# A change to a kernel

A Trainium2 kernel in raw Bass. Each change is traced through the code before it is run; then its result is given, and at the end why.

## The inputs

From the reference program:

~~~python
kernel_name = 'mk_cond_resid_d1_seqx_r4_ac04f9'
~~~

The reference program's inputs, by name, type and shape:

~~~text
x: float32 [32, 64, 1024]
cond_512: float32 [32, 128]
L0_cond_weights: float32 [4, 64, 64, 3]
L0_cond_biases: float32 [4, 64]
L0_cond_mod_w: float32 [4, 64, 128]
L0_cond_mod_b: float32 [4, 64]
~~~

## The kernel

This version passes the check below. Parts that the changes do not touch are left out, as marked.

~~~python
from contextlib import ExitStack
import concourse.bass as bass
from concourse import mybir
F32 = mybir.dt.float32
ACT = mybir.ActivationFunctionType
ALU = mybir.AluOpType
AX_X = mybir.AxisListType.X
P = 128
BLUR = (1, 3, 3, 1)
BLURS = (1, 6, 15, 20, 15, 6, 1)
V_A0, V_B0, V_E1, V_E2, V_D3, V_SB1, V_SB2, NVEC = range(8)
W_S0, W_D3, W_C, W_E2, W_A0, NPV = range(6)
def modulated_conv_kernel(nc, x, cond, weights, biases, mod_w, mod_b, out):
    B, C, L = x.shape
    LAYERS, _, _, K = weights.shape
    STYLE = cond.shape[1]
    PAIRS = B // 2
    SCALE2 = 1.0 / (C * K * K)
    SCALE = float(SCALE2 ** 0.5)
    EPS = 1e-8
    BP = B + 2
    NR, NF, NH = 3, 5, 7
    EDGE = 3
    XW = L + 6
    NO, NE = 259, 260
    NM, NQ = 256, 128
    BASE = 506
    NX, NO_T, NW = 4, 7, 3
    ctx = ExitStack()
    with ctx:
        def sb(name, shape, dt=F32):
            return ctx.enter_context(nc.sbuf_tensor(name, shape, dt))
        def ps(name, shape):
            return ctx.enter_context(nc.psum_tensor(name, shape, F32))
        def sem(name):
            return ctx.enter_context(nc.semaphore(name))
        def bufs(make, name, n, *a):
            return [make(f"{name}{s}", *a) for s in range(n)]
# ... lines 39 to 47 left out
        style = sb("style", [P, LAYERS, B])
# ... lines 49 to 60 left out
        cid1 = sb("cid1", [C, 8, C])
        coef = sb("coef", [C, len(BLUR), 1])
        prod = sb("prod", [C, K, len(BLUR), C])
        F_st = sb("F_st", [P, NF, C])
        V_st = sb("V_st", [P, K, C])
        G_mv = sb("G_mv", [P, K, C])
        w0T = sb("w0T", [P, K, C])
        w2T = sb("w2T", [P, K, C])
# ... lines 69 to 71 left out
        z_st = sb("z_st", [P, 3, P])
        o_st = sb("o_st", [P, 3, C])
        xe = sb("xe", [C, 2, B, 8])
        xse = sb("xse", [C, 2, B, 8])
        x0e = sb("x0e", [P, 2, B, 7])
        ye = sb("ye", [P, 2, B, 6])
        ze = sb("ze", [P, 2, B, 5])
        yc = sb("yc", [P, B])
        zc = sb("zc", [P, B])
        oc = sb("oc", [P, B])
        oe = sb("oe", [C, B, 2, EDGE])
        oep = sb("oep", [P, PAIRS, 2, EDGE])
        xin = bufs(sb, "xin", NX, [P, XW])
        w0s = bufs(sb, "w0s", 2, [P, K, C])
        u = bufs(sb, "u", 2, [P, 2, 3, 260])
        uu = bufs(sb, "uu", 2, [P, 2, 2, NQ + 1])
        A_sb = sb("A_sb", [P, K + 1, C])
        R_sb = bufs(sb, "R_sb", 2, [P, NR, C])
        Hw = bufs(sb, "Hw", NW, [P, 2, NH + 5, C])
        t_sb = bufs(sb, "t_sb", 2, [P, 2, NQ])
        s_sb = bufs(sb, "s_sb", 2, [P, 2, NM])
        z_sb = bufs(sb, "z_sb", 2, [P, L])
        r_sb = sb("r_sb", [P, 2, 2, NM])
        ot = bufs(sb, "ot", NO_T, [P, L])
        p_m2 = ps("p_m2", [P, 2, 512])
        p_m13 = ps("p_m13", [P, 2, 2, 256])
        p_lo = ps("p_lo", [P, 2, 512])
        p_le = ps("p_le", [P, 2, 512])
        p_R, p_H, p_Ho = p_lo, p_le[:, 0], p_le[:, 1]
# ... lines 101 to 104 left out
        w_loaded = sem("w_loaded")
# ... lines 106 to 108 left out
        e_loaded = sem("e_loaded")
# ... lines 110 to 113 left out
        blur_step = sem("blur_step")
        copied = {n: sem(f"copied_{n}") for n in ("styleT", "wsumT", "w0T", "G_mv", "V_st", "F_st", "w2T", "o_st")}
        made = {n: sem(f"made_{n}") for n in ("cid", "bias", "wsum", "style2", "dt", "s0", "e2", "e1", "a0", "vec", "y_st", "z_st",
                                              "zc", "xse", "x0e", "ye", "ze", "yc", "c", "oe", "oep")}
        dve_step = sem("dve_step")
        act_step = sem("act_step")
        sqrt_done = sem("sqrt_done")
# ... lines 121 to 123 left out
        uo_made = sem("uo_made")
        ud_made = sem("ud_made")
        uu_made = sem("uu_made")
        A_made = sem("A_made")
        R_done = sem("R_done")
        R_evac = sem("R_evac")
        H_done = sem("H_done")
        H_evac = sem("H_evac")
        H_added = sem("H_added")
        H_sums1 = sem("H_sums1")
        H_sums = sem("H_sums")
        H_placed = bufs(sem, "H_placed", NW)
        H_crossed = sem("H_crossed")
        m2_done = sem("m2_done")
        m13_done = sem("m13_done")
        t_made = sem("t_made")
        s_made = sem("s_made")
        r_made = sem("r_made")
        z_made = sem("z_made")
        out_made = sem("out_made")
        edge_put = sem("edge_put")
        stored = bufs(sem, "stored", NO_T)
        def wait(eng, s, value):
            if value > 0:
                eng.wait_ge(s, value)
        def placed(p):
            return p // NW + (p % NW > 0)
        def col(v, n):
            return vec[:, v, n:n + 1]
        def pcol(v, p):
            return pvec[:, v, p:p + 1]
        block = ctx.enter_context(nc.Block())
        @block.gpsimd
        def _(pool):
# ... lines 158 to 161 left out
            for t in (z_st, xe, x0e, ye, ze, y_st):
                pool.memset(t[:], 0.0).then_inc(zeroed, 1)
            for j, v in enumerate(BLUR):
                pool.memset(coef[:, j], v / 4).then_inc(coef_made, 1)
            pool.wait_ge(made["s0"], 1)
            pool.wait_ge(e_loaded, 32)
            for side in range(2):
                pool.tensor_tensor(xse[:, side], xe[:, side],
                                   style[0:C, 0, :].unsqueeze(2).to_broadcast([C, B, 8]), ALU.mult)\
                    .then_inc(made["xse"], 1)
            pool.wait_ge(zeroed, 7)
            pool.wait_ge(copied["w2T"], 1)
            for dst, src in ((z_st[C:P, 0, 0:C], w2T[C:P, 0]), (z_st[0:C, 1, 0:C], w2T[0:C, 1]),
                             (z_st[0:C, 1, C:P], w2T[0:C, 0]), (z_st[C:P, 1, 0:C], w2T[C:P, 2]),
                             (z_st[C:P, 1, C:P], w2T[C:P, 1]), (z_st[0:C, 2, C:P], w2T[0:C, 2])):
                pool.tensor_copy(dst, src).then_inc(made["z_st"], 1)
            pool.wait_ge(t_made, 1)
            pool.wait_ge(w_loaded, 16)
            pool.wait_ge(coef_made, len(BLUR))
            n = len(BLUR)
            for k in range(K):
                pool.tensor_tensor(prod[:, k], wn[:, 1, :, k].unsqueeze(1).to_broadcast([C, n, C]),
                                   coef[:].to_broadcast([C, n, C]), ALU.mult).then_inc(blur_step, 1)
            for k in range(K):
                pool.wait_ge(blur_step, K + k)
                pool.tensor_tensor(y_st[0:C, k:k + n], y_st[0:C, k:k + n], prod[:, k], ALU.add).then_inc(blur_step, 1)
            pool.wait_ge(blur_step, 2 * K)
            pool.tensor_copy(y_st[C:P, 4:6], y_st[0:C, 2:4]).then_inc(made["y_st"], 1)
            pool.wait_ge(made["oep"], 2)
            for p in range(PAIRS):
                wait(pool, stored[p % NO_T], 16 * (p // NO_T))
                ends = ot[p % NO_T][:]
                ends = bass.AP(ends.tensor, ends.offset, [list(ends.ap[0]), [L - EDGE, 2], [1, EDGE]])
                pool.tensor_copy(ends, oep[:, p]).then_inc(edge_put, 1)
        @block.sync
        def _(sp):
            sp.dma_start(mwn[:], mod_w.rearrange("(t l) c s -> (l c) t s", t=2)).then_inc(mw_loaded, 16)
            sp.dma_start(wn[:], weights.rearrange("l o i k -> o l i k")).then_inc(w_loaded, 16)
            def load(p):
                wait(sp, le_done, p - NX + 1)
                wait(sp, out_made, p - NX + 1)
                sp.dma_start(xin[p % NX][:, 1:1 + L], x[2 * p:2 * p + 2].rearrange("a c l -> (a c) l"))\
                    .then_inc(x_loaded[p % NX], 16)
            def place_H(p):
                w = Hw[p % NW]
                sp.wait_ge(H_sums, 2 * (p + 1))
                sp.wait_ge(H_evac, p + 1)
                sp.dma_start(w[C:P, 1], w[0:C, 0]).then_inc(H_placed[p % NW], 16)
                sp.dma_start(w[0:C, 1], w[C:P, 0]).then_inc(H_placed[p % NW], 16)
            def store(p):
                if p < PAIRS - 1:
                    sp.wait_ge(out_made, p + 1)
                else:
                    sp.wait_ge(z_made, 2 * PAIRS)
                sp.wait_ge(edge_put, p + 1)
                sp.dma_start(out[2 * p:2 * p + 2].rearrange("a c l -> (a c) l"), ot[p % NO_T][:])\
                    .then_inc(stored[p % NO_T], 16)
            sp.wait_ge(padded, NX)
            for p in range(4):
                load(p)
            sp.wait_ge(zeroed, 3)
            sp.dma_start(xe[:, 0, :, 1:8], x[:, :, 0:7].rearrange("b c n -> c b n")).then_inc(e_loaded, 16)
            sp.dma_start(xe[:, 1, :, 0:7], x[:, :, L - 7:L].rearrange("b c n -> c b n")).then_inc(e_loaded, 16)
            place_H(1)
            for p in range(PAIRS):
                if p + 2 < PAIRS:
                    place_H(p + 2)
                if p + 4 < PAIRS:
                    load(p + 4)
                store(p)
            for s in range(NO_T):
                sp.wait_ge(stored[s], 16 * len(range(s, PAIRS, NO_T)))
        @block.tensor
        def _(pe):
            def taps_transposed(l, bank, c0):
                for k in range(K):
                    for h in range(2):
# ... lines 239 to 289 left out
            def layer0(p, bank, n, first, done):
                for k in range(K):
                    for s in range(2):
                        rows = slice(s * C, (s + 1) * C)
                        for h in range(2):
                            i0 = h * BASE + first + k
                            ins = pe.matmul(bank[h * C:(h + 1) * C, s, 0:n], w0s[p % 2][rows, k, :],
                                            xin[p % NX][rows, i0:i0 + 2 * n - 1:2], start=(k == 0),
                                            stop=(k == K - 1), skip_group_check=True)
                ins.then_inc(done, 1)
            def layer0_odd(p):
                pe.wait_ge(w0s_made, p + 1)
                pe.wait_ge(x_loaded[p % NX], 16 * (p // NX + 1))
                wait(pe, uo_made, p)
                if p > 0:
                    pe.wait_ge(R_evac, 2 * (p + 1))
                layer0(p, p_lo, NO, 1, lo_done)
            def layer0_even(p):
                wait(pe, ud_made, p)
                wait(pe, H_evac, min(p + 1, PAIRS))
                wait(pe, H_sums, 2 * min(p + 1, PAIRS))
                layer0(p, p_le, NE, 0, le_done)
            def compose_R(p):
                pe.wait_ge(A_made, p + 1)
                wait(pe, R_evac, 2 * p)
                pe.wait_ge(uo_made, max(p, 1))
                for b, (even, odd) in enumerate(((((0, 2), 0), ((1,), 0)),
                                                 (((1,), 1), ((0, 2), 0)),
                                                 (((0, 2), 1), ((1, 3), 1)))):
                    for s in range(2):
                        rows = slice(s * C, (s + 1) * C)
                        for h, (blocks, to) in enumerate((even, odd)):
                            ins = pe.matmul(p_R[h * C:(h + 1) * C, s, to * C:(to + len(blocks)) * C], V_st[rows, K - 1 - b, :],
                                            A_sb[rows, blocks[0]:blocks[-1] + 1:2, :], start=(b == 0),
                                            stop=(b == K - 1), skip_group_check=True)
                ins.then_inc(R_done, 1)
            def compose_H(p):
                wait(pe, H_evac, p)
                wait(pe, H_sums, 2 * p)
                pe.wait_ge(R_evac, 2 * (p + 1))
                pe.wait_ge(ud_made, max(p, 1))
                for c in range(NF):
                    for s in range(2):
                        ins = pe.matmul(p_H[s * C:(s + 1) * C, c * C:(c + NR) * C], F_st[0:C, c, :],
                                        R_sb[s][0:C, 0:NR].rearrange("p a c -> p (a c)"), start=(c == 0),
                                        stop=(c == NF - 1), skip_group_check=True)
                        if c < NF - 1:
                            pe.matmul(p_Ho[s * C:(s + 1) * C, (c + 1) * C:(c + NR) * C], F_st[C:P, c, :],
                                      R_sb[s][C:P, 0:NR - 1].rearrange("p a c -> p (a c)"), start=(c == 0),
                                      stop=(c == NF - 2), skip_group_check=True)
                ins.then_inc(H_done, 1)
            def tap(p, h, s, blk):
                return Hw[p % NW][h * C:(h + 1) * C, 0 if h == s else 1, blk, :]
            def product(p, bank, j, blocks):
                for k, blk in enumerate(blocks):
                    for s in range(2):
                        for h in range(2):
                            ins = pe.matmul(bank(h)[s * C:(s + 1) * C], tap(p, h, s, blk),
                                            u[p % 2][h * C:(h + 1) * C, s, j, k:k + NM], start=(k == 0),
                                            stop=(k == len(blocks) - 1), skip_group_check=True)
                return ins
            def product_2(p):
                if p == 0:
                    pe.wait_ge(H_crossed, 2)
                else:
                    pe.wait_ge(H_placed[p % NW], 32 * placed(p))
                pe.wait_ge(uo_made, p + 1)
                wait(pe, s_made, 2 * p)
                def part(c, blocks, moving):
                    for k, blk in enumerate(blocks):
                        for s in range(2):
                            for h in range(2):
                                ins = pe.matmul(p_m2[s * C:(s + 1) * C, h, c * NQ:(c + 1) * NQ], tap(p, h, s, blk),
                                                moving(s, slice(h * C, (h + 1) * C), k), start=(k == 0),
                                                stop=(k == len(blocks) - 1), skip_group_check=True)
                    return ins
                part(0, (10, 11), lambda s, rows, k: u[p % 2][rows, s, 1, 2 * k + 1:2 * k + 2 * NQ:2])
                pe.wait_ge(uu_made, p + 1)
                part(1, (7, 9), lambda s, rows, k: uu[p % 2][rows, s, 0, k:k + NQ])
                part(2, (8, 0), lambda s, rows, k: uu[p % 2][rows, s, 1, k:k + NQ]).then_inc(m2_done, 1)
            def product_1(p):
                pe.wait_ge(ud_made, p + 1)
                wait(pe, z_made, 2 * p)
                product(p, lambda h: p_m13[:, h, 0, 0:NM], 0, (6, 4, 2, 0))
            def product_3(p):
                product(p, lambda h: p_m13[:, h, 1, 0:NM], 2, (5, 3, 1)).then_inc(m13_done, 1)
            layer0_odd(0)
            layer0(0, p_le, NE, 0, le_done)
            pe.wait_ge(copied["V_st"], 1)
            compose_R(0)
            pe.wait_ge(made["cid"], 1)
# ... lines 381 to 425 left out
            def edge_z():
                pe.wait_ge(made["ye"], 1)
                for k in range(3):
                    ins = pe.matmul(p_e[:, 0:2 * B * 4], z_st[:, k, :], ye[:, :, :, k:k + 4],
                                    start=(k == 0), stop=(k == 2))
                ins.then_inc(put["ze"], 1)
            def edge_out():
                pe.wait_ge(made["ze"], 1)
                for k in range(3):
                    for side in range(2):
                        ins = pe.matmul(p_e[side * C:(side + 1) * C, 0:B * EDGE], o_st[:, k, :],
                                        ze[:, side, :, k:k + EDGE], start=(k == 0), stop=(k == 2),
                                        skip_group_check=True)
                ins.then_inc(put["oe"], 1)
            for p in range(PAIRS):
# ... lines 441 to 462 left out
                    edge_out()
                if p + 2 < PAIRS:
                    compose_H(p + 2)
                product_3(p)
                if p == 1:
                    edge_z()
        @block.scalar
        def _(act):
            def copy(o, a, signal=act_step):
                act.activation(o, a, ACT.Copy).then_inc(signal, 1)
            act.dma_start(cn[:], cond).then_inc(cond_loaded, 16)
            act.dma_start(bn[0:LAYERS], mod_b).then_inc(b_loaded, 16)
# ... lines 475 to 483 left out
            V = wn[:, 2].rearrange("o i k -> o k i")
# ... lines 485 to 491 left out
            def make_A(p):
                wait(act, R_done, p)
                act.activation(A_sb[:, 0:K], G_mv[:], ACT.Copy, scale=pcol(W_E2, p)).then_inc(A_made, 1)
            def evac_R(p):
                act.wait_ge(R_done, p + 1)
                wait(act, H_done, p)
                for s in range(2):
                    act.activation(R_sb[s][:], p_R[:, s, 0:NR * C].rearrange("p (a c) -> p a c", c=C),
                                   ACT.Copy, scale=col(V_E1, p * 2 + s)).then_inc(R_evac, 1)
# ... lines 501 to 504 left out
            def evac_H(p):
                act.wait_ge(H_done, p + 1)
                wait(act, m13_done, p - NW + 1)
                wait(act, H_placed[p % NW], 32 * placed(p - NW))
                act.activation(Hw[p % NW][:, 0, 0:NH], p_H[:, 0:NH * C].rearrange("p (a c) -> p a c", c=C), ACT.Copy,
                               scale=pcol(W_A0, p)).then_inc(H_evac, 1)
# ... lines 511 to 524 left out
            act.wait_ge(copied["G_mv"], 1)
            act.wait_ge(padded, NX + 2)
            make_A(0)
            act.wait_ge(made["e1"], 1)
            evac_R(0)
            act.wait_ge(put["FT"], 1)
            act.activation(F_st[:], p_m2[:, 1, 0:NF * C].rearrange("p (a c) -> p a c", c=C), ACT.Copy,
                           scale=1.0 / 32).then_inc(copied["F_st"], 1)
            make_A(1)
            act.wait_ge(put["w2T"], 1)
            copy(w2T[:], p_m13[:, 0, 1, 0:3 * C].rearrange("p (k c) -> p k c", c=C), copied["w2T"])
            scale_w0(1)
            act.wait_ge(made["a0"], 1)
            evac_H(0)
            evac_R(1)
            act.wait_ge(H_sums, 2)
            act.activation(Hw[0][0:C, 1], Hw[0][C:P, 0], ACT.Copy).then_inc(H_crossed, 1)
            make_A(2)
            act.wait_ge(put["oT"], 1)
            act.activation(o_st[:], p_m13[:, 1, 0, 0:3 * C].rearrange("p (a c) -> p a c", c=C), ACT.Copy,
                           scale=0.125).then_inc(copied["o_st"], 1)
            evac_H(1)
            for p in range(PAIRS):
# ... lines 548 to 561 left out
        def _(dve):
# ... lines 563 to 572 left out
            def then():
                dve.wait_ge(*last[0])
            def tt(o, a, b, op, name=None):
                step(dve.tensor_tensor(o, a, b, op), name)
            def ts(o, a, s1, s2=None, op0=ALU.mult, op1=ALU.bypass, name=None):
                if s2 is None:
                    step(dve.tensor_scalar(o, a, s1, None, op0), name)
                else:
                    step(dve.tensor_scalar(o, a, s1, s2, op0, op1), name)
            def stt(o, a, s1, b, op0, op1, name=None):
                step(dve.scalar_tensor_tensor(out=o, in0=a, scalar=s1, in1=b, op0=op0, op1=op1), name)
# ... lines 584 to 621 left out
            def sum_taps(p):
                dve.wait_ge(H_evac, p + 1)
                w = Hw[p % NW]
                dve.scalar_tensor_tensor(out=w[:, 0, 1:6], in0=p_Ho[:, C:6 * C].rearrange("p (a c) -> p a c", c=C),
                                         scalar=pcol(W_A0, p), in1=w[:, 0, 1:6], op0=ALU.mult, op1=ALU.add)\
                   .then_inc(H_added, 1)
                dve.wait_ge(H_added, p + 1)
                dve.tensor_tensor(w[:, 0, 9:6:-1], w[:, 0, 2:7:2], w[:, 0, 1:6:2], ALU.add).then_inc(H_sums1, 1)
                dve.wait_ge(H_sums1, p + 1)
                dve.tensor_tensor(w[:, 0, 10], w[:, 0, 7], w[:, 0, 8], ALU.add).then_inc(H_sums, 1)
                dve.tensor_tensor(w[:, 0, 11], w[:, 0, 9], w[:, 0, 0], ALU.add).then_inc(H_sums, 1)
            def make_uu(p):
                dve.wait_ge(uo_made, p + 1)
                wait(dve, m2_done, p - 1)
                even = u[p % 2][:, :, 1, 0:NO:2]
                even = bass.AP(even.tensor, even.offset, [list(even.ap[0]), list(even.ap[1]), [2, 2], [2, NQ + 1]])
                dve.tensor_tensor(uu[p % 2][:], even,
                                  u[p % 2][:, :, 1, 1:NO:2].unsqueeze(2).to_broadcast([P, 2, 2, NQ + 1]),
                                  ALU.subtract).then_inc(uu_made, 1)
            def add_parts(p):
                dve.wait_ge(t_made, p + 1)
                wait(dve, z_made, 2 * (p - 1))
                for h in range(2):
                    dve.scalar_tensor_tensor(out=s_sb[p % 2][:, h].rearrange("p (j b) -> p b j", b=2),
                                             in0=p_m2[:, h, NQ:3 * NQ].rearrange("p (b j) -> p b j", b=2),
                                             scalar=pcol(W_D3, p),
                                             in1=t_sb[p % 2][:, h].unsqueeze(1).to_broadcast([P, 2, NQ]),
                                             op0=ALU.mult, op1=ALU.add).then_inc(s_made, 1)
            def add_x_first(p):
                dve.wait_ge(s_made, 2 * (p + 1))
                for h in range(2):
                    n1 = EDGE + 1 + h * BASE
                    dve.tensor_tensor(r_sb[:, h], xin[p % NX][:, n1:n1 + 2 * NM].rearrange("p (m a) -> p a m", a=2),
                                      s_sb[p % 2][:, h].unsqueeze(1).to_broadcast([P, 2, NM]), ALU.add)\
                       .then_inc(r_made, 1)
            def finish(p):
                last = p == PAIRS - 1
                to = ot[p % NO_T] if last else z_sb[p % 2]
                dve.wait_ge(m13_done, p + 1)
                dve.wait_ge(s_made, 2 * (p + 1))
                if last:
                    dve.wait_ge(r_made, 2)
                    wait(dve, stored[p % NO_T], 16 * (p // NO_T))
                else:
                    wait(dve, out_made, p - 1)
                for h in range(2):
                    n0, m0 = EDGE + h * BASE, 3 * h
                    add = r_sb[:, h, :, m0:] if last else s_sb[p % 2][:, h, m0:].unsqueeze(1).to_broadcast([P, 2, NM - m0])
                    dve.scalar_tensor_tensor(out=to[:, n0 + 2 * m0:n0 + 2 * NM].rearrange("p (m a) -> p a m", a=2),
                                             in0=p_m13[:, h, :, m0:NM], scalar=pcol(W_D3, p), in1=add,
                                             op0=ALU.mult, op1=ALU.add).then_inc(z_made, 1)
            def add_x(p):
                dve.wait_ge(z_made, 2 * (p + 1))
                wait(dve, stored[p % NO_T], 16 * (p // NO_T))
                dve.tensor_tensor(ot[p % NO_T][:, EDGE:L - EDGE], xin[p % NX][:, EDGE + 1:L - EDGE + 1],
                                  z_sb[p % 2][:, EDGE:L - EDGE], ALU.add).then_inc(out_made, 1)
            dve.wait_ge(put["demod"], 1)
            ts(dt_[:], p_m2[:, 0, 256:256 + LAYERS * B].rearrange("p (l b) -> p l b", b=B), SCALE2, EPS,
               ALU.mult, ALU.add, "dt")
# ... lines 681 to 710 left out
            then()
            dve.wait_ge(put["yc"], 1)
            tt(yc[:], p_m2[:, 0, 0:B], vec[:, V_E1, 0:B], ALU.mult)
            then()
            stt(yc[:], vec[:, V_SB1, 0:B], 2.0, yc[:], ALU.mult, ALU.add, "yc")
            sum_taps(0)
            dve.wait_ge(H_sums, 2)
            dve.tensor_scalar(Hw[0][C:P, 1], Hw[0][0:C, 0], 1.0, None, ALU.mult).then_inc(H_crossed, 1)
            dve.wait_ge(put["zc"], 1)
            tt(zc[:], p_m13[:, 0, 0, 0:B], vec[:, V_E2, 0:B], ALU.mult)
            then()
# ... lines 722 to 729 left out
            def bc(v, rows, width):
                return vec[rows, v, 0:B].unsqueeze(2).to_broadcast([rows.stop - rows.start, B, width])
# ... lines 732 to 744 left out
            def edge_x0():
                dve.wait_ge(put["x0e"], 1)
                edge(x0e[0:C], one_below_the_other, lo, 6, V_A0, V_B0, None)
                then()
                ts(x0e[C:P, :, :, 0:6], x0e[0:C, :, :, 1:7], 1.0, name="x0e")
# ... lines 750 to 755 left out
            def edge_z():
                dve.wait_ge(put["ze"], 1)
                edge(ze, one_after_the_other, all_, 4, V_E2, V_SB2, "ze")
            def edge_out():
                dve.wait_ge(put["oe"], 1)
                for op in range(3):
                    for side in range(2):
                        d = oe[:, :, side, :]
                        if op == 0:
                            tt(d, one_below_the_other(side, EDGE), bc(V_D3, lo, EDGE), ALU.mult)
                        elif op == 1:
                            ts(d, d, bias[0:C, 3:4], op0=ALU.add)
                        else:
                            first = 4 if side else 1
                            tt(d, d, xe[:, side, :, first:first + EDGE], ALU.add, "oe" if side else None)
                    then()
                for s in range(2):
                    ts(oep[s * C:(s + 1) * C], oe[:, s:B:2], 1.0, name="oep")
            for p in range(PAIRS):
                if p + 1 < PAIRS:
                    make_diffs(p + 1)
                add_parts(p)
                if p + 1 < PAIRS:
                    make_uu(p + 1)
                if p == PAIRS - 1:
                    add_x_first(p)
                if p == 0:
                    edge_x0()
                if p == 1:
                    edge_y()
                if p == 2:
                    edge_out()
                if p + 2 < PAIRS:
                    sum_taps(p + 2)
                finish(p)
                if p < PAIRS - 1:
                    add_x(p)
                if p == 1:
                    edge_z()
_INS = ["x", "cond_512", "L0_cond_weights", "L0_cond_biases", "L0_cond_mod_w", "L0_cond_mod_b"]
def kernel(**inputs):
    import numpy as _np
    import concourse.bacc as _bacc
# ... lines 799 to 802 left out
    for name in _INS:
        a = _np.ascontiguousarray(inputs[name])
        arrays[f"in_{name}_dram"] = a
        args.append(nc.dram_tensor(f"in_{name}_dram", a.shape, _mybir.dt.from_np(a.dtype), kind="ExternalInput").ap())
    shape = inputs["x"].shape
    args.append(nc.dram_tensor("out_0_dram", shape, _mybir.dt.float32, kind="ExternalOutput").ap())
# ... lines 809 to 812 left out
~~~

## The check

Each version is built for the chip and then run in the instruction-level simulator with its race detector on. The run must end, and the outputs must be finite and agree with the reference within bounds. A version can fail by a data race, a semaphore race, a deadlock, NaN or inf, wrong values, a read of memory that it has not written, or a refusal by the build. The simulator fills memory that was never written with NaN and refuses most reads of bytes that still belong to an earlier tile.

## Change 1, to the kernel above

~~~diff
--- before.py
+++ after.py
@@ -24,8 +24,10 @@
     XW = L + 6
     NO, NE = 259, 260
     NM, NQ = 256, 128
-    BASE = 506
+    BASE = 508
+    LATE = 4
     NX, NO_T, NW = 4, 7, 3
+    NX_L = EDGE + 384
     ctx = ExitStack()
     with ctx:
         def sb(name, shape, dt=F32):
@@ -61,7 +63,7 @@
         cid1 = sb("cid1", [C, 8, C])
         coef = sb("coef", [C, len(BLUR), 1])
         prod = sb("prod", [C, K, len(BLUR), C])
-        F_st = sb("F_st", [P, NF, C])
+        F_st = sb("F_st", [P, NF + 3, C])
         V_st = sb("V_st", [P, K, C])
         G_mv = sb("G_mv", [P, K, C])
         w0T = sb("w0T", [P, K, C])
@@ -84,14 +86,14 @@
         xin = bufs(sb, "xin", NX, [P, XW])
         w0s = bufs(sb, "w0s", 2, [P, K, C])
         u = bufs(sb, "u", 2, [P, 2, 3, 260])
-        uu = bufs(sb, "uu", 2, [P, 2, 2, NQ + 1])
-        A_sb = sb("A_sb", [P, K + 1, C])
+        uu = bufs(sb, "uu", 2, [P, 2, 2, 2, NQ + 1])
+        A_sb = sb("A_sb", [P, K, C])
         R_sb = bufs(sb, "R_sb", 2, [P, NR, C])
-        Hw = bufs(sb, "Hw", NW, [P, 2, NH + 5, C])
+        Hw = bufs(sb, "Hw", NW, [P, 2, NH + 7, C])
         t_sb = bufs(sb, "t_sb", 2, [P, 2, NQ])
         s_sb = bufs(sb, "s_sb", 2, [P, 2, NM])
         z_sb = bufs(sb, "z_sb", 2, [P, L])
-        r_sb = sb("r_sb", [P, 2, 2, NM])
+        e_sb = sb("e_sb", [P, 2, NM])
         ot = bufs(sb, "ot", NO_T, [P, L])
         p_m2 = ps("p_m2", [P, 2, 512])
         p_m13 = ps("p_m13", [P, 2, 2, 256])
@@ -114,7 +116,7 @@
         blur_step = sem("blur_step")
         copied = {n: sem(f"copied_{n}") for n in ("styleT", "wsumT", "w0T", "G_mv", "V_st", "F_st", "w2T", "o_st")}
         made = {n: sem(f"made_{n}") for n in ("cid", "bias", "wsum", "style2", "dt", "s0", "e2", "e1", "a0", "vec", "y_st", "z_st",
-                                              "zc", "xse", "x0e", "ye", "ze", "yc", "c", "oe", "oep")}
+                                              "zc", "xse", "x0e", "ye", "ze", "yc", "c", "oe", "oep", "F_dup")}
         dve_step = sem("dve_step")
         act_step = sem("act_step")
         sqrt_done = sem("sqrt_done")
@@ -135,19 +137,30 @@
         H_placed = bufs(sem, "H_placed", NW)
         H_crossed = sem("H_crossed")
         m2_done = sem("m2_done")
+        m1_done = sem("m1_done")
+        mid_done = sem("mid_done")
         m13_done = sem("m13_done")
         t_made = sem("t_made")
         s_made = sem("s_made")
-        r_made = sem("r_made")
+        e_made = sem("e_made")
         z_made = sem("z_made")
         out_made = sem("out_made")
         edge_put = sem("edge_put")
+        edges_stored = sem("edges_stored")
         stored = bufs(sem, "stored", NO_T)
         def wait(eng, s, value):
             if value > 0:
                 eng.wait_ge(s, value)
         def placed(p):
             return p // NW + (p % NW > 0)
+        def sum_blocks(eng, p):
+            eng.wait_ge(H_added, p + 1)
+            w = Hw[p % NW]
+            eng.tensor_tensor(w[:, 0, 9:6:-1], w[:, 0, 2:7:2], w[:, 0, 1:6:2], ALU.add).then_inc(H_sums1, 1)
+            eng.tensor_tensor(w[:, 0, 12:14], w[:, 0, 6:1:-4], w[:, 0, 4::-4], ALU.add).then_inc(H_sums, 1)
+            eng.wait_ge(H_sums1, p + 1)
+            eng.tensor_tensor(w[:, 0, 10], w[:, 0, 7], w[:, 0, 8], ALU.add).then_inc(H_sums, 1)
+            eng.tensor_tensor(w[:, 0, 11], w[:, 0, 9], w[:, 0, 0], ALU.add).then_inc(H_sums, 1)
         def col(v, n):
             return vec[:, v, n:n + 1]
         def pcol(v, p):
@@ -163,20 +176,9 @@
                 pool.memset(t[:], 0.0).then_inc(zeroed, 1)
             for j, v in enumerate(BLUR):
                 pool.memset(coef[:, j], v / 4).then_inc(coef_made, 1)
-            pool.wait_ge(made["s0"], 1)
-            pool.wait_ge(e_loaded, 32)
-            for side in range(2):
-                pool.tensor_tensor(xse[:, side], xe[:, side],
-                                   style[0:C, 0, :].unsqueeze(2).to_broadcast([C, B, 8]), ALU.mult)\
-                    .then_inc(made["xse"], 1)
+            pool.wait_ge(made["e2"], 1)
+            pool.wait_ge(w_loaded, 16)
             pool.wait_ge(zeroed, 7)
-            pool.wait_ge(copied["w2T"], 1)
-            for dst, src in ((z_st[C:P, 0, 0:C], w2T[C:P, 0]), (z_st[0:C, 1, 0:C], w2T[0:C, 1]),
-                             (z_st[0:C, 1, C:P], w2T[0:C, 0]), (z_st[C:P, 1, 0:C], w2T[C:P, 2]),
-                             (z_st[C:P, 1, C:P], w2T[C:P, 1]), (z_st[0:C, 2, C:P], w2T[0:C, 2])):
-                pool.tensor_copy(dst, src).then_inc(made["z_st"], 1)
-            pool.wait_ge(t_made, 1)
-            pool.wait_ge(w_loaded, 16)
             pool.wait_ge(coef_made, len(BLUR))
             n = len(BLUR)
             for k in range(K):
@@ -187,12 +189,39 @@
                 pool.tensor_tensor(y_st[0:C, k:k + n], y_st[0:C, k:k + n], prod[:, k], ALU.add).then_inc(blur_step, 1)
             pool.wait_ge(blur_step, 2 * K)
             pool.tensor_copy(y_st[C:P, 4:6], y_st[0:C, 2:4]).then_inc(made["y_st"], 1)
-            pool.wait_ge(made["oep"], 2)
-            for p in range(PAIRS):
+            pool.wait_ge(copied["F_st"], 1)
+            pool.tensor_copy(F_st[C:P, NF:], F_st[0:C, 0:3]).then_inc(made["F_dup"], 1)
+            pool.wait_ge(copied["w2T"], 1)
+            for dst, src in ((z_st[C:P, 0, 0:C], w2T[C:P, 0]), (z_st[0:C, 1, 0:C], w2T[0:C, 1]),
+                             (z_st[0:C, 1, C:P], w2T[0:C, 0]), (z_st[C:P, 1, 0:C], w2T[C:P, 2]),
+                             (z_st[C:P, 1, C:P], w2T[C:P, 1]), (z_st[0:C, 2, C:P], w2T[0:C, 2])):
+                pool.tensor_copy(dst, src).then_inc(made["z_st"], 1)
+            pool.wait_ge(made["s0"], 1)
+            pool.wait_ge(e_loaded, 32)
+            for side in range(2):
+                pool.tensor_tensor(xse[:, side], xe[:, side],
+                                   style[0:C, 0, :].unsqueeze(2).to_broadcast([C, B, 8]), ALU.mult)\
+                    .then_inc(made["xse"], 1)
+            def add_x(p, n0, n1):
+                pool.wait_ge(z_made, 4 * (p + 1))
+                wait(pool, stored[p % NO_T], 16 * (p // NO_T))
+                pool.tensor_tensor(ot[p % NO_T][:, n0:n1], xin[p % NX][:, n0 + 1:n1 + 1],
+                                   z_sb[p % 2][:, n0:n1], ALU.add).then_inc(out_made, 1)
+            def put_edges(p):
+                pool.wait_ge(made["oep"], 2)
                 wait(pool, stored[p % NO_T], 16 * (p // NO_T))
                 ends = ot[p % NO_T][:]
                 ends = bass.AP(ends.tensor, ends.offset, [list(ends.ap[0]), [L - EDGE, 2], [1, EDGE]])
                 pool.tensor_copy(ends, oep[:, p]).then_inc(edge_put, 1)
+            sum_blocks(pool, 1)
+            for p in range(PAIRS):
+                if p > 0:
+                    add_x(p - 1, EDGE, L - EDGE)
+                if p + 2 < PAIRS:
+                    sum_blocks(pool, p + 2)
+                if p >= LATE:
+                    put_edges(p)
+            add_x(PAIRS - 1, EDGE, NX_L)
         @block.sync
         def _(sp):
             sp.dma_start(mwn[:], mod_w.rearrange("(t l) c s -> (l c) t s", t=2)).then_inc(mw_loaded, 16)
@@ -204,18 +233,24 @@
                     .then_inc(x_loaded[p % NX], 16)
             def place_H(p):
                 w = Hw[p % NW]
-                sp.wait_ge(H_sums, 2 * (p + 1))
+                sp.wait_ge(H_sums, 3 * (p + 1))
                 sp.wait_ge(H_evac, p + 1)
                 sp.dma_start(w[C:P, 1], w[0:C, 0]).then_inc(H_placed[p % NW], 16)
                 sp.dma_start(w[0:C, 1], w[C:P, 0]).then_inc(H_placed[p % NW], 16)
             def store(p):
-                if p < PAIRS - 1:
-                    sp.wait_ge(out_made, p + 1)
+                rows = out[2 * p:2 * p + 2].rearrange("a c l -> (a c) l")
+                sp.wait_ge(out_made, p + 1 if p < PAIRS - 1 else PAIRS + 1)
+                if p < LATE:
+                    sp.dma_start(rows[:, EDGE:L - EDGE], ot[p % NO_T][:, EDGE:L - EDGE]).then_inc(stored[p % NO_T], 16)
                 else:
-                    sp.wait_ge(z_made, 2 * PAIRS)
-                sp.wait_ge(edge_put, p + 1)
-                sp.dma_start(out[2 * p:2 * p + 2].rearrange("a c l -> (a c) l"), ot[p % NO_T][:])\
-                    .then_inc(stored[p % NO_T], 16)
+                    sp.wait_ge(edge_put, p - LATE + 1)
+                    sp.dma_start(rows, ot[p % NO_T][:]).then_inc(stored[p % NO_T], 16)
+            def store_edges(p):
+                sp.wait_ge(made["oep"], 2)
+                ends = out[2 * p:2 * p + 2].rearrange("a c l -> (a c) l")
+                for side in range(2):
+                    sp.dma_start(ends[:, side * (L - EDGE):side * (L - EDGE) + EDGE], oep[:, p, side])\
+                        .then_inc(edges_stored, 16)
             sp.wait_ge(padded, NX)
             for p in range(4):
                 load(p)
@@ -229,6 +264,9 @@
                 if p + 4 < PAIRS:
                     load(p + 4)
                 store(p)
+                if LATE <= p < 2 * LATE:
+                    store_edges(p - LATE)
+            sp.wait_ge(edges_stored, 32 * LATE)
             for s in range(NO_T):
                 sp.wait_ge(stored[s], 16 * len(range(s, PAIRS, NO_T)))
         @block.tensor
@@ -303,40 +341,46 @@
                 wait(pe, uo_made, p)
                 if p > 0:
                     pe.wait_ge(R_evac, 2 * (p + 1))
+                wait(pe, e_made, 2 * (p - 1))
                 layer0(p, p_lo, NO, 1, lo_done)
             def layer0_even(p):
                 wait(pe, ud_made, p)
                 wait(pe, H_evac, min(p + 1, PAIRS))
-                wait(pe, H_sums, 2 * min(p + 1, PAIRS))
+                wait(pe, H_added, min(p + 1, PAIRS))
                 layer0(p, p_le, NE, 0, le_done)
             def compose_R(p):
                 pe.wait_ge(A_made, p + 1)
                 wait(pe, R_evac, 2 * p)
                 pe.wait_ge(uo_made, max(p, 1))
-                for b, (even, odd) in enumerate(((((0, 2), 0), ((1,), 0)),
-                                                 (((1,), 1), ((0, 2), 0)),
-                                                 (((0, 2), 1), ((1, 3), 1)))):
+                for b, (even, odd) in enumerate((((slice(0, 3, 2), 0, 2), (slice(1, 2), 0, 1)),
+                                                 ((slice(1, 2), 1, 1), (slice(0, 3, 2), 0, 2)),
+                                                 ((slice(0, 3, 2), 1, 2), (slice(1, 3), 1, 2)))):
                     for s in range(2):
                         rows = slice(s * C, (s + 1) * C)
-                        for h, (blocks, to) in enumerate((even, odd)):
-                            ins = pe.matmul(p_R[h * C:(h + 1) * C, s, to * C:(to + len(blocks)) * C], V_st[rows, K - 1 - b, :],
-                                            A_sb[rows, blocks[0]:blocks[-1] + 1:2, :], start=(b == 0),
+                        for h, (blocks, to, n) in enumerate((even, odd)):
+                            ins = pe.matmul(p_R[h * C:(h + 1) * C, s, to * C:(to + n) * C], V_st[rows, K - 1 - b, :],
+                                            A_sb[rows, blocks, :], start=(b == 0),
                                             stop=(b == K - 1), skip_group_check=True)
                 ins.then_inc(R_done, 1)
             def compose_H(p):
                 wait(pe, H_evac, p)
-                wait(pe, H_sums, 2 * p)
+                wait(pe, H_added, p)
                 pe.wait_ge(R_evac, 2 * (p + 1))
                 pe.wait_ge(ud_made, max(p, 1))
+                def part(bank, row, s, f, a, n, to, **k):
+                    rows = slice(row * C, (row + 1) * C)
+                    return pe.matmul(bank[s * C:(s + 1) * C, to * C:(to + n) * C], F_st[rows, f, :],
+                                     R_sb[s][rows, a:a + n].rearrange("p a c -> p (a c)"), skip_group_check=True, **k)
                 for c in range(NF):
                     for s in range(2):
-                        ins = pe.matmul(p_H[s * C:(s + 1) * C, c * C:(c + NR) * C], F_st[0:C, c, :],
-                                        R_sb[s][0:C, 0:NR].rearrange("p a c -> p (a c)"), start=(c == 0),
-                                        stop=(c == NF - 1), skip_group_check=True)
+                        part(p_H, 0, s, c, 0, 2 if c < 3 else 3, c, start=(c == 0), stop=(c == NF - 1))
                         if c < NF - 1:
-                            pe.matmul(p_Ho[s * C:(s + 1) * C, (c + 1) * C:(c + NR) * C], F_st[C:P, c, :],
-                                      R_sb[s][C:P, 0:NR - 1].rearrange("p a c -> p (a c)"), start=(c == 0),
-                                      stop=(c == NF - 2), skip_group_check=True)
+                            part(p_Ho, 1, s, c, 0, 2, c + 1, start=(c == 0), stop=False)
+                if p == 0:
+                    pe.wait_ge(made["F_dup"], 1)
+                for c in range(3):
+                    for s in range(2):
+                        ins = part(p_Ho, 1, s, NF + c, 2, 1, c + 2, start=False, stop=(c == 2))
                 ins.then_inc(H_done, 1)
             def tap(p, h, s, blk):
                 return Hw[p % NW][h * C:(h + 1) * C, 0 if h == s else 1, blk, :]
@@ -348,6 +392,14 @@
                                             u[p % 2][h * C:(h + 1) * C, s, j, k:k + NM], start=(k == 0),
                                             stop=(k == len(blocks) - 1), skip_group_check=True)
                 return ins
+            def part(p, bank, blocks, moving):
+                for k, blk in enumerate(blocks):
+                    for s in range(2):
+                        for h in range(2):
+                            ins = pe.matmul(bank(h)[s * C:(s + 1) * C], tap(p, h, s, blk),
+                                            moving(slice(h * C, (h + 1) * C), s, k), start=(k == 0),
+                                            stop=(k == len(blocks) - 1), skip_group_check=True)
+                return ins
             def product_2(p):
                 if p == 0:
                     pe.wait_ge(H_crossed, 2)
@@ -355,24 +407,29 @@
                     pe.wait_ge(H_placed[p % NW], 32 * placed(p))
                 pe.wait_ge(uo_made, p + 1)
                 wait(pe, s_made, 2 * p)
-                def part(c, blocks, moving):
-                    for k, blk in enumerate(blocks):
-                        for s in range(2):
-                            for h in range(2):
-                                ins = pe.matmul(p_m2[s * C:(s + 1) * C, h, c * NQ:(c + 1) * NQ], tap(p, h, s, blk),
-                                                moving(s, slice(h * C, (h + 1) * C), k), start=(k == 0),
-                                                stop=(k == len(blocks) - 1), skip_group_check=True)
-                    return ins
-                part(0, (10, 11), lambda s, rows, k: u[p % 2][rows, s, 1, 2 * k + 1:2 * k + 2 * NQ:2])
-                pe.wait_ge(uu_made, p + 1)
-                part(1, (7, 9), lambda s, rows, k: uu[p % 2][rows, s, 0, k:k + NQ])
-                part(2, (8, 0), lambda s, rows, k: uu[p % 2][rows, s, 1, k:k + NQ]).then_inc(m2_done, 1)
+                w, ww = u[p % 2], uu[p % 2]
+                part(p, lambda h: p_m2[:, h, 0:NQ], (10, 11),
+                     lambda rows, s, k: w[rows, s, 1, 2 * k + 1:2 * k + 2 * NQ:2])
+                pe.wait_ge(uu_made, 2 * (p + 1))
+                part(p, lambda h: p_m2[:, h, NQ:2 * NQ], (7, 9), lambda rows, s, k: ww[rows, s, 1, 0, k:k + NQ])
+                part(p, lambda h: p_m2[:, h, 2 * NQ:3 * NQ], (8, 0), lambda rows, s, k: ww[rows, s, 1, 1, k:k + NQ])\
+                    .then_inc(m2_done, 1)
             def product_1(p):
+                wait(pe, z_made, 4 * p)
+                ww = uu[p % 2]
+                part(p, lambda h: p_m13[:, h, 0, 0:NQ], (6, 2), lambda rows, s, k: ww[rows, s, 0, 0, k:k + NQ])
+                part(p, lambda h: p_m13[:, h, 0, NQ:2 * NQ], (4, 0), lambda rows, s, k: ww[rows, s, 0, 1, k:k + NQ])\
+                    .then_inc(m1_done, 1)
+            def product_1_mid(p):
                 pe.wait_ge(ud_made, p + 1)
-                wait(pe, z_made, 2 * p)
-                product(p, lambda h: p_m13[:, h, 0, 0:NM], 0, (6, 4, 2, 0))
+                pe.wait_ge(uo_made, min(p + 2, PAIRS))
+                pe.wait_ge(R_evac, 2 * min(p + 3, PAIRS))
+                w = u[p % 2]
+                part(p, lambda h: p_lo[:, h, 2 * NQ:3 * NQ], (12, 13),
+                     lambda rows, s, k: w[rows, s, 0, 2 * k + 1:2 * k + 2 * NQ:2]).then_inc(mid_done, 1)
             def product_3(p):
-                product(p, lambda h: p_m13[:, h, 1, 0:NM], 2, (5, 3, 1)).then_inc(m13_done, 1)
+                bank = (lambda h: p_m13[:, h, 1, 0:NM]) if p < PAIRS - 1 else (lambda h: p_le[:, h, 0:NM])
+                product(p, bank, 2, (5, 3, 1)).then_inc(m13_done, 1)
             layer0_odd(0)
             layer0(0, p_le, NE, 0, le_done)
             pe.wait_ge(copied["V_st"], 1)
@@ -463,6 +520,7 @@
                     edge_out()
                 if p + 2 < PAIRS:
                     compose_H(p + 2)
+                product_1_mid(p)
                 product_3(p)
                 if p == 1:
                     edge_z()
@@ -528,7 +586,7 @@
             act.wait_ge(made["e1"], 1)
             evac_R(0)
             act.wait_ge(put["FT"], 1)
-            act.activation(F_st[:], p_m2[:, 1, 0:NF * C].rearrange("p (a c) -> p a c", c=C), ACT.Copy,
+            act.activation(F_st[:, 0:NF], p_m2[:, 1, 0:NF * C].rearrange("p (a c) -> p a c", c=C), ACT.Copy,
                            scale=1.0 / 32).then_inc(copied["F_st"], 1)
             make_A(1)
             act.wait_ge(put["w2T"], 1)
@@ -537,7 +595,7 @@
             act.wait_ge(made["a0"], 1)
             evac_H(0)
             evac_R(1)
-            act.wait_ge(H_sums, 2)
+            act.wait_ge(H_sums, 3)
             act.activation(Hw[0][0:C, 1], Hw[0][C:P, 0], ACT.Copy).then_inc(H_crossed, 1)
             make_A(2)
             act.wait_ge(put["oT"], 1)
@@ -625,56 +683,61 @@
                 dve.scalar_tensor_tensor(out=w[:, 0, 1:6], in0=p_Ho[:, C:6 * C].rearrange("p (a c) -> p a c", c=C),
                                          scalar=pcol(W_A0, p), in1=w[:, 0, 1:6], op0=ALU.mult, op1=ALU.add)\
                    .then_inc(H_added, 1)
-                dve.wait_ge(H_added, p + 1)
-                dve.tensor_tensor(w[:, 0, 9:6:-1], w[:, 0, 2:7:2], w[:, 0, 1:6:2], ALU.add).then_inc(H_sums1, 1)
-                dve.wait_ge(H_sums1, p + 1)
-                dve.tensor_tensor(w[:, 0, 10], w[:, 0, 7], w[:, 0, 8], ALU.add).then_inc(H_sums, 1)
-                dve.tensor_tensor(w[:, 0, 11], w[:, 0, 9], w[:, 0, 0], ALU.add).then_inc(H_sums, 1)
             def make_uu(p):
                 dve.wait_ge(uo_made, p + 1)
-                wait(dve, m2_done, p - 1)
-                even = u[p % 2][:, :, 1, 0:NO:2]
-                even = bass.AP(even.tensor, even.offset, [list(even.ap[0]), list(even.ap[1]), [2, 2], [2, NQ + 1]])
-                dve.tensor_tensor(uu[p % 2][:], even,
-                                  u[p % 2][:, :, 1, 1:NO:2].unsqueeze(2).to_broadcast([P, 2, 2, NQ + 1]),
-                                  ALU.subtract).then_inc(uu_made, 1)
+                dve.wait_ge(ud_made, p + 1)
+                wait(dve, m13_done, p - 1)
+                for s in range(2):
+                    even = u[p % 2][:, s, 0:2, 0:NO:2]
+                    even = bass.AP(even.tensor, even.offset, [list(even.ap[0]), list(even.ap[1]), [2, 2], [2, NQ + 1]])
+                    dve.tensor_tensor(uu[p % 2][:, s], even,
+                                      u[p % 2][:, s, 0:2, 1:NO:2].unsqueeze(2).to_broadcast([P, 2, 2, NQ + 1]),
+                                      ALU.subtract).then_inc(uu_made, 1)
             def add_parts(p):
                 dve.wait_ge(t_made, p + 1)
-                wait(dve, z_made, 2 * (p - 1))
+                wait(dve, z_made, 4 * (p - 1))
                 for h in range(2):
-                    dve.scalar_tensor_tensor(out=s_sb[p % 2][:, h].rearrange("p (j b) -> p b j", b=2),
+                    dve.scalar_tensor_tensor(out=s_sb[p % 2][:, h].rearrange("p (b j) -> p b j", b=2),
                                              in0=p_m2[:, h, NQ:3 * NQ].rearrange("p (b j) -> p b j", b=2),
                                              scalar=pcol(W_D3, p),
                                              in1=t_sb[p % 2][:, h].unsqueeze(1).to_broadcast([P, 2, NQ]),
                                              op0=ALU.mult, op1=ALU.add).then_inc(s_made, 1)
-            def add_x_first(p):
+            def add_mid(p):
+                dve.wait_ge(mid_done, p + 1)
                 dve.wait_ge(s_made, 2 * (p + 1))
+                wait(dve, z_made, 4 * p)
                 for h in range(2):
-                    n1 = EDGE + 1 + h * BASE
-                    dve.tensor_tensor(r_sb[:, h], xin[p % NX][:, n1:n1 + 2 * NM].rearrange("p (m a) -> p a m", a=2),
-                                      s_sb[p % 2][:, h].unsqueeze(1).to_broadcast([P, 2, NM]), ALU.add)\
-                       .then_inc(r_made, 1)
+                    dve.scalar_tensor_tensor(out=e_sb[:, h].rearrange("p (b j) -> p b j", b=2),
+                                             in0=p_lo[:, h, 2 * NQ:3 * NQ].unsqueeze(1).to_broadcast([P, 2, NQ]),
+                                             scalar=pcol(W_D3, p),
+                                             in1=s_sb[p % 2][:, h].rearrange("p (b j) -> p b j", b=2),
+                                             op0=ALU.mult, op1=ALU.add).then_inc(e_made, 1)
             def finish(p):
+                def parity(a, from_, add):
+                    for h in range(2):
+                        n0, n = EDGE + h * BASE, BASE // 4 if h == 0 else NQ
+                        to = z_sb[p % 2][:, n0:n0 + 4 * n].rearrange("p (j b a) -> p b j a", b=2, a=2)
+                        dve.scalar_tensor_tensor(out=to[:, :, :, a], in0=from_(h)[:, :, 0:n], scalar=pcol(W_D3, p),
+                                                 in1=add[:, h].rearrange("p (b j) -> p b j", b=2)[:, :, 0:n],
+                                                 op0=ALU.mult, op1=ALU.add).then_inc(z_made, 1)
                 last = p == PAIRS - 1
-                to = ot[p % NO_T] if last else z_sb[p % 2]
-                dve.wait_ge(m13_done, p + 1)
-                dve.wait_ge(s_made, 2 * (p + 1))
                 if last:
-                    dve.wait_ge(r_made, 2)
-                    wait(dve, stored[p % NO_T], 16 * (p // NO_T))
+                    dve.wait_ge(m1_done, p + 1)
                 else:
-                    wait(dve, out_made, p - 1)
-                for h in range(2):
-                    n0, m0 = EDGE + h * BASE, 3 * h
-                    add = r_sb[:, h, :, m0:] if last else s_sb[p % 2][:, h, m0:].unsqueeze(1).to_broadcast([P, 2, NM - m0])
-                    dve.scalar_tensor_tensor(out=to[:, n0 + 2 * m0:n0 + 2 * NM].rearrange("p (m a) -> p a m", a=2),
-                                             in0=p_m13[:, h, :, m0:NM], scalar=pcol(W_D3, p), in1=add,
-                                             op0=ALU.mult, op1=ALU.add).then_inc(z_made, 1)
-            def add_x(p):
-                dve.wait_ge(z_made, 2 * (p + 1))
+                    dve.wait_ge(m13_done, p + 1)
+                dve.wait_ge(e_made, 2 * (p + 1))
+                wait(dve, out_made, p - 1)
+                parity(0, lambda h: p_m13[:, h, 0].rearrange("p (b j) -> p b j", b=2), e_sb)
+                if last:
+                    dve.wait_ge(m13_done, p + 1)
+                odd = p_le[:, :, 0:NM] if last else p_m13[:, :, 1]
+                parity(1, lambda h: odd[:, h].rearrange("p (j b) -> p b j", b=2), s_sb[p % 2])
+            def add_x_last():
+                p = PAIRS - 1
+                dve.wait_ge(z_made, 4 * PAIRS)
                 wait(dve, stored[p % NO_T], 16 * (p // NO_T))
-                dve.tensor_tensor(ot[p % NO_T][:, EDGE:L - EDGE], xin[p % NX][:, EDGE + 1:L - EDGE + 1],
-                                  z_sb[p % 2][:, EDGE:L - EDGE], ALU.add).then_inc(out_made, 1)
+                dve.tensor_tensor(ot[p % NO_T][:, NX_L:L - EDGE], xin[p % NX][:, NX_L + 1:L - EDGE + 1],
+                                  z_sb[p % 2][:, NX_L:L - EDGE], ALU.add).then_inc(out_made, 1)
             dve.wait_ge(put["demod"], 1)
             ts(dt_[:], p_m2[:, 0, 256:256 + LAYERS * B].rearrange("p (l b) -> p l b", b=B), SCALE2, EPS,
                ALU.mult, ALU.add, "dt")
@@ -714,7 +777,8 @@
             then()
             stt(yc[:], vec[:, V_SB1, 0:B], 2.0, yc[:], ALU.mult, ALU.add, "yc")
             sum_taps(0)
-            dve.wait_ge(H_sums, 2)
+            sum_blocks(dve, 0)
+            dve.wait_ge(H_sums, 3)
             dve.tensor_scalar(Hw[0][C:P, 1], Hw[0][0:C, 0], 1.0, None, ALU.mult).then_inc(H_crossed, 1)
             dve.wait_ge(put["zc"], 1)
             tt(zc[:], p_m13[:, 0, 0, 0:B], vec[:, V_E2, 0:B], ALU.mult)
@@ -777,21 +841,19 @@
                 add_parts(p)
                 if p + 1 < PAIRS:
                     make_uu(p + 1)
-                if p == PAIRS - 1:
-                    add_x_first(p)
                 if p == 0:
                     edge_x0()
                 if p == 1:
                     edge_y()
                 if p == 2:
                     edge_out()
+                add_mid(p)
                 if p + 2 < PAIRS:
                     sum_taps(p + 2)
                 finish(p)
-                if p < PAIRS - 1:
-                    add_x(p)
                 if p == 1:
                     edge_z()
+            add_x_last()
 _INS = ["x", "cond_512", "L0_cond_weights", "L0_cond_biases", "L0_cond_mod_w", "L0_cond_mod_b"]
 def kernel(**inputs):
     import numpy as _np
~~~

### Trace

**Step 1. Inventory, in the diff's order.**
- Constants: `BASE` 506→508, `LATE = 4`, `NX_L = EDGE + 384` = 387.
- SBUF: `F_st` gains 3 blocks, `uu` a dimension, `A_sb` loses a block, `Hw` goes to 14 blocks, `r_sb` becomes `e_sb`.
- Semaphores: `F_dup`, `m1_done`, `mid_done`, `e_made`, `edges_stored` are new. `H_sums` takes 3 increments per pair, `uu_made` 2, `z_made` 4.
- New `sum_blocks(eng, p)`: run by dve for p=0, by pool for p≥1.
- - Pool: prologue reordered; it takes over `add_x`, and keeps the edge copies, now `put_edges`, only for p≥4.
- SP: new counts in `place_H`, a split `store`, and `store_edges`.
- PE: `e_made` wait, `H_added` waits, rewritten `compose_R` and `compose_H`, `product_1` split, `product_1_mid` into `p_lo` columns 256:384, last `product_3` into `p_le`.
- ACT: `F_st[:, 0:NF]`, `H_sums` 3.
- DVE: `make_uu`, `add_parts`, `add_mid`, `finish`, `add_x_last`.

**Step 2. Geometry.** The old last write ended at 3+506+512 = 1021 = L-EDGE, so L=1024. Now h=0 writes 3..510 (n=127) and h=1 writes 511..1022, inside `z_sb`. Only columns below 1021 are stored. `layer0` reads `xin` up to 508+2+518 = 1028, below XW=1030. The pad memset is left out, so its reach is not visible.

**Step 3. Is the new decomposition of product 1 right?** `w[:, 0, 6:1:-4]` is blocks 6,2 and `4::-4` is 4,0, so block 12 = 6+4 and block 13 = 2+0. Mid gives (H6+H4)u[2j+1]+(H2+H0)u[2j+3]. Adding H6(u[2j]-u[2j+1]) and H2(u[2j+2]-u[2j+3]) gives the even output. The odd one uses H4 and H0 on the other difference. `uu` has 129 entries, and k:k+128 ends at entry 128. `s_sb` is now "(b j)" in both writer and readers. The arithmetic holds.

**Step 4. Does `H_sums` mix engines?** DVE runs `sum_blocks(dve, 0)` and waits for `H_sums` 3. Pool's `sum_blocks(pool, 1)` waits for `H_added` 2, raised by `sum_taps(1)`, whose call is left out but is not among the printed lines before that wait. On that placement the handover is ordered. On Pool, block 10 waits for `H_sums1`, and each core reads its own partitions.

**Step 5. `compose_H`.** F blocks 0..2 of the upper half need R block 2 at outputs 2..4; the copies sit at `F_st[C:P, NF:]`, guarded by `F_dup`. In bank `p_Ho`, starts occur only at c=0 and later matmuls write without start. Columns 1..2 are first cleared and written; later columns have clear bits and are overwritten, then accumulated, as the Trainium skill's PSUM page describes. The stationary and moving operands share partitions.

**Step 6. `p_lo` shared by mid.** `layer0` uses columns 0:259, so 256..258 overlap. `product_1_mid(p)` waits for `uo_made` p+2 and `R_evac` 2(p+3). The next `layer0_odd(p+2)` waits for `e_made` 2(p+1), which is `add_mid(p)`. At the last pair `z_made` 4p in `product_1` covers the earlier mid read, since `finish` follows `e_made`, provided the unprinted call precedes mid. The definition of `p_e` is left out, so its relation to these columns cannot be checked.

**Step 7. Last `product_3` in `p_le`.** `ud_made` PAIRS in mid covers the even-layer readers. `parity(0)` reads `p_m13` while PE writes `p_le`, in different banks. This closes.

**Step 8. Do the engines still advance?** DVE `add_mid(0)` needs `mid_done` 1; PE needs `uo_made` 2 and `H_added` 2 for it, both earlier than `sum_taps(2)`. Pool iteration p needs `z_made` 4p and `H_added` p+3, neither of which needs a later Pool result: `finish(p)` needs only `out_made` p-1, raised by `add_x(p-2)` at Pool iteration p-1. No cycle shows in the printed lines.

**Step 9. Who raises `out_made`?** Previously DVE alone, in order. Now Pool raises it in `add_x(p-1, ...)` for each iteration and in the final `add_x(PAIRS - 1, EDGE, NX_L)`. DVE raises it in `add_x_last`. The total is PAIRS+1, and the last `store` waits for exactly that, so it is safe.

**Step 10. Can another wait be met by DVE's increment?** Take PAIRS=8 for concreteness; PAIRS itself is not printed, and the argument uses only relative indices. `store(6)` waits for `out_made` ≥ 7, intended as `add_x(0)`..`add_x(6)`. `add_x_last` waits for `z_made` 32 and `stored[0]` 16. `finish(7)` has `wait(dve, out_made, p - 1)`, which is 6, so it guarantees only `add_x(0)`..`add_x(5)`. Pool's `add_x(6)` waits for `z_made` 28 and runs in Pool iteration 7. It uses `z_sb[0]` while `finish(7)` uses `z_sb[1]`, so no buffer wait forces the order.

**Step 11. Does something else order them?** `product_1(7)` waits for `z_made` 28, raised by DVE, not by Pool. The `stored[0]` wait concerns `store(0)`. There is no load after pair 7, so SP adds no edge. `store(6)` also waits for `edge_put` 6-4+1 = 3, raised by `put_edges(6)` at the end of Pool iteration 6, before `add_x(6)`. Nothing orders `add_x(6)` with DVE's increment. With Pool behind, `out_made` is 6, DVE makes it 7, and `store(6)` passes while `ot[6]` is unwritten or half written. The engines are ordered only by semaphores, as the Trainium skill's big-picture page states.

**Step 12. Remaining places.** `load(p)` for p≤7 waits for `out_made` ≤4, long before DVE's increment is possible. `edges_stored` totals 4·2·16 = 128 = 32·LATE. `store` for p<4 and `store_edges` write disjoint columns. `uu` reuse waits for `m13_done`, which follows `product_1`.

**Step 13. Weighing.** The wait on `out_made` in `store(PAIRS-2)` can be met by Pool's `add_x(PAIRS-2)` or by DVE's `add_x_last`. The missing order is present on every schedule, even if the usual timing has Pool first and the values right. The unordered read of `ot` follows from that same ambiguous wait, so a semaphore race is the forecast first failure. The unseen `p_e` and pad lines remain secondary.

Verdict before the run: it fails with a semaphore race (chance of passing: 8 in 100).

### Result

The version failed with a semaphore race.

~~~text
SemaphoreRace: DVE (I-3710) increments semaphore 191:out_made from 16 to 17 and is not ordered after SP (I-418)'s wait for it >= 15, which can be met by Pool (I-252) (incremented it to 15) and also by this update: on hardware the wait may pass after either.
~~~

## Trying a fix

Steps 10 and 11 found this. With PAIRS = 16, SP's wait for 15 is store(14), Pool's increment to 15 is add_x(14), and DVE's 16 to 17 is add_x_last. DVE must follow add_x(14); one wait supplies that without another semaphore.

~~~diff
--- before.py
+++ after.py
@@ -736,4 +736,5 @@
                 p = PAIRS - 1
                 dve.wait_ge(z_made, 4 * PAIRS)
+                dve.wait_ge(out_made, PAIRS - 1)
                 wait(dve, stored[p % NO_T], 16 * (p // NO_T))
                 dve.tensor_tensor(ot[p % NO_T][:, NX_L:L - EDGE], xin[p % NX][:, NX_L + 1:L - EDGE + 1],
~~~

DVE's only increment of out_made now follows Pool's fifteenth, so it cannot stand in for add_x(14) at store(14). The last store still needs all 17 increments. Pool's add_x(14) needs z_made 60 and an old store, neither of which depends on add_x_last, so no cycle appears. H_sums also changes engines, but its handover is ordered through H_added. The remaining risk is a value or pad fault in left-out lines. Chance of passing: 88 in 100.

The patched version passed the check.

The run confirms that one DVE wait closes the reported race; the patched version was not run on a chip. It cures the fault, and gives up the overlap of `add_x(14)` with DVE's part of the last add. "DVE must follow add_x(14)" says too much: only its increment of `out_made` has to, or else it has to follow SP's wait. The forecast's `H_sums` handover rests on the left-out call of `sum_taps(1)`.

## Why change 1 failed

By the rule behind the message, an increment that a wait does not count races with it when it can stand in for one that the wait counts and is ordered neither after the wait nor after the increments that the wait counts. The increment in `add_x_last` was ordered after neither. Before the change, DVE alone raised `out_made`, in program order, and the last store waited for `z_made` instead, so no other engine's increment could stand in.

A chip could be harmed: the Trainium skill's big-picture page says that the engines synchronize only through semaphores, so `ot[0]` could be stored before `add_x(14)` finishes. Not run.

The trace in hindsight. Steps 10 and 11 decided it. The stand-in of 8 pairs is really 16, so their `store(6)` with 7, and `out_made` 6, become `store(14)` with 15, and 14; the relative argument carries over unchanged.

Step 9 is loose: "for each iteration" is false, since `if p > 0` leaves iteration 0 without an increment. Pool gives 15 + 1 and DVE 1, and its total PAIRS+1 = 17 agrees with the message.

Step 5 names the wrong half. The terms with R block 2 at outputs 2..4 belong to F blocks 0..2 of the lower half: the old code multiplied `F_st[0:C, c, :]` by all `NR` blocks, but `F_st[C:P, c, :]` only by `0:NR - 1`. The change copies `F_st[0:C, 0:3]` to `F_st[C:P, NF:]` and takes R block 2 from the upper rows. The slip does not touch the verdict.

Step 8's "needs only" is too narrow: through `product_2(p)` and `H_placed`, `finish(p)` for p≥1 also needs Pool's `sum_blocks(p)`. That runs before Pool's loop for p=1 and in iteration p-2 after that, so this need closes no cycle either.

Steps 2, 4 and 6 rested partly on left-out lines: the pad, the call of `sum_taps(1)`, and `p_e` with the place of the `product_1` call. The patched version keeps those parts and passes the simulator; that settles nothing about the chip.

To carry over. When part of a counted job moves to another engine but both keep raising one semaphore, check every wait on it, the one before the last too: could the second engine's increment arrive in place of the one that wait means?
